# Reordered VectorE work in the phase-1 group, and filler matmuls that keep the PE busy around each image's waits

A Trainium2 kernel in raw Bass, reviewed for correctness before it was run.

## The reference

~~~python
import numpy as np
import jax
import jax.numpy as jnp
def _softmax(x, axis=-1):
    return jax.nn.softmax(x, axis=axis)
def _gelu(x):
    return jax.nn.gelu(x, approximate=True)
def _silu(x):
    return jax.nn.silu(x)
def _sigmoid(x):
    return jax.nn.sigmoid(x)
def _layernorm(x, axis=-1, eps=1e-5):
    m = jnp.mean(x, axis=axis, keepdims=True)
    v = jnp.var(x, axis=axis, keepdims=True)
    return (x - m) / jnp.sqrt(v + eps)
def _scatter_add(tgt, idx, src, axis=0):
    return tgt.at[idx].add(src)
def _segment_sum(src, seg, n):
    return jax.ops.segment_sum(src, seg, n)
kernel_name = 'mk_conv_preact_d1_conv_nchw256_46dfaa'
def setup_inputs(seed: int = 0):
    np.random.seed(seed)
    _w = jnp.asarray
    def _rec_inputs():
        import jax
        import jax.numpy as jnp
        _gk = jax.random.key(seed)
        x = -0.000125 + 0.9999 * jax.random.normal(jax.random.fold_in(_gk, 1), (8, 256, 128, 128), jnp.float32)
        return x
    x = _rec_inputs()
    def _L0_conv_setup():
        import jax, jax.numpy as jnp
        import numpy as np
        N_FEATS = 256
        N_HEAD = 8
        EPS_LN = 1e-05
        def sine_pos_embed(h, w, num_pos_feats, dtype=jnp.float32):
            eps = 1e-06
            scale = 2.0 * np.pi
            temperature = 10000.0
            y = (jnp.arange(1, h + 1, dtype=dtype) / (h + eps) * scale)[:, None, None]
            x = (jnp.arange(1, w + 1, dtype=dtype) / (w + eps) * scale)[None, :, None]
            dim_t = jnp.arange(num_pos_feats, dtype=dtype)
            dim_t = temperature ** (2.0 * jnp.floor(dim_t / 2.0) / num_pos_feats)
            def interleave(t):
                return jnp.stack((jnp.sin(t[..., 0::2]), jnp.cos(t[..., 1::2])), axis=-1).reshape(t.shape[:-1] + (num_pos_feats,))
            py = jnp.broadcast_to(interleave(y / dim_t), (h, w, num_pos_feats))
            px = jnp.broadcast_to(interleave(x / dim_t), (h, w, num_pos_feats))
            return jnp.concatenate((py, px), axis=-1)
        def _ln(t, g, b, eps=EPS_LN):
            mu = jnp.mean(t, axis=-1, keepdims=True)
            var = jnp.var(t, axis=-1, keepdims=True)
            return (t - mu) * jax.lax.rsqrt(var + eps) * g + b
        key = jax.random.key(seed)
        ks = jax.random.split(key, 4)
        b, c, h, w = (8, N_FEATS, 128, 128)
        d_k = c // N_HEAD
        s = 0.02
        return dict(x=jax.random.normal(ks[0], (b, c, h, w), jnp.float32), Wq=jax.random.normal(ks[1], (c, c), jnp.float32) * s, bq=jnp.zeros((c,), jnp.float32), Wk=jax.random.normal(ks[2], (c, c), jnp.float32) * s, bk=jnp.zeros((c,), jnp.float32), Wv=jax.random.normal(ks[3], (c, c), jnp.float32) * s, bv=jnp.zeros((c,), jnp.float32), gK=jnp.ones((N_HEAD, d_k), jnp.float32), bK=jnp.zeros((N_HEAD, d_k), jnp.float32), gV=jnp.ones((N_HEAD, d_k), jnp.float32), bV=jnp.zeros((N_HEAD, d_k), jnp.float32), g_ln=jnp.ones((c,), jnp.float32), b_ln=jnp.zeros((c,), jnp.float32))
    _L0_conv_all = _L0_conv_setup()
    _L0_conv_in = {k: v for k, v in _L0_conv_all.items() if k in ('Wq', 'bq', 'Wk', 'bk', 'Wv', 'bv', 'gK', 'bK', 'gV', 'bV', 'g_ln', 'b_ln', )}
    del _L0_conv_all
    return {
        "x": x,
        "L0_conv_Wq": _L0_conv_in["Wq"],
        "L0_conv_bq": _L0_conv_in["bq"],
        "L0_conv_Wk": _L0_conv_in["Wk"],
        "L0_conv_bk": _L0_conv_in["bk"],
        "L0_conv_Wv": _L0_conv_in["Wv"],
        "L0_conv_bv": _L0_conv_in["bv"],
        "L0_conv_gK": _L0_conv_in["gK"],
        "L0_conv_bK": _L0_conv_in["bK"],
        "L0_conv_gV": _L0_conv_in["gV"],
        "L0_conv_bV": _L0_conv_in["bV"],
        "L0_conv_g_ln": _L0_conv_in["g_ln"],
        "L0_conv_b_ln": _L0_conv_in["b_ln"],
    }
def reference(x, L0_conv_Wq, L0_conv_bq, L0_conv_Wk, L0_conv_bk, L0_conv_Wv, L0_conv_bv, L0_conv_gK, L0_conv_bK, L0_conv_gV, L0_conv_bV, L0_conv_g_ln, L0_conv_b_ln):
    import jax
    import jax.numpy as jnp
    def _L0_conv_ref(x, Wq, bq, Wk, bk, Wv, bv, gK, bK, gV, bV, g_ln, b_ln):
        import jax, jax.numpy as jnp
        import numpy as np
        N_FEATS = 256
        N_HEAD = 8
        EPS_LN = 1e-05
        def sine_pos_embed(h, w, num_pos_feats, dtype=jnp.float32):
            eps = 1e-06
            scale = 2.0 * np.pi
            temperature = 10000.0
            y = (jnp.arange(1, h + 1, dtype=dtype) / (h + eps) * scale)[:, None, None]
            x = (jnp.arange(1, w + 1, dtype=dtype) / (w + eps) * scale)[None, :, None]
            dim_t = jnp.arange(num_pos_feats, dtype=dtype)
            dim_t = temperature ** (2.0 * jnp.floor(dim_t / 2.0) / num_pos_feats)
            def interleave(t):
                return jnp.stack((jnp.sin(t[..., 0::2]), jnp.cos(t[..., 1::2])), axis=-1).reshape(t.shape[:-1] + (num_pos_feats,))
            py = jnp.broadcast_to(interleave(y / dim_t), (h, w, num_pos_feats))
            px = jnp.broadcast_to(interleave(x / dim_t), (h, w, num_pos_feats))
            return jnp.concatenate((py, px), axis=-1)
        def _ln(t, g, b, eps=EPS_LN):
            mu = jnp.mean(t, axis=-1, keepdims=True)
            var = jnp.var(t, axis=-1, keepdims=True)
            return (t - mu) * jax.lax.rsqrt(var + eps) * g + b
        b, c, h, w = x.shape
        d_k = c // N_HEAD
        n = h * w
        pos = sine_pos_embed(h, w, c // 2, dtype=x.dtype).reshape(1, n, c)
        xs = jnp.transpose(x, (0, 2, 3, 1)).reshape(b, n, c)
        qk_in = xs + pos
        def proj(t, W, bias):
            return (t @ W.T + bias).reshape(b, n, N_HEAD, d_k).transpose(0, 2, 1, 3)
        q = proj(qk_in, Wq, bq)
        k = proj(qk_in, Wk, bk)
        v = proj(xs, Wv, bv)
        k = _ln(k, gK[None, :, None, :], bK[None, :, None, :])
        v = _ln(v, gV[None, :, None, :], bV[None, :, None, :])
        scores = jnp.einsum('bhnd,bhne->bhde', k, v) / n
        out = jnp.einsum('bhnd,bhde->bhne', q, scores)
        out = out.transpose(0, 2, 1, 3).reshape(b, n, c)
        out = out + out
        out = _ln(out, g_ln, b_ln)
        return jnp.transpose(out.reshape(b, h, w, c), (0, 3, 1, 2))
    def _gn(v, G=32, eps=1e-5):
        B_, C_, H_, W_ = v.shape
        g = v.reshape(B_, G, C_ // G, H_, W_)
        m = jnp.mean(g, axis=(2, 3, 4), keepdims=True)
        s = jnp.var(g, axis=(2, 3, 4), keepdims=True)
        return ((g - m) / jnp.sqrt(s + eps)).reshape(v.shape)
    def _ln_c(v, eps=1e-6):
        m = jnp.mean(v, axis=1, keepdims=True)
        s = jnp.var(v, axis=1, keepdims=True)
        return (v - m) / jnp.sqrt(s + eps)
    def _ln_t(v, eps=1e-5):
        m = jnp.mean(v, axis=-1, keepdims=True)
        s = jnp.var(v, axis=-1, keepdims=True)
        return (v - m) / jnp.sqrt(s + eps)
    def _to_tokens(v):
        B_, C_, H_, W_ = v.shape
        return v.reshape(B_, C_, H_ * W_).transpose(0, 2, 1)
    def _from_tokens(t, like):
        B_, C_, H_, W_ = like.shape
        return t.transpose(0, 2, 1).reshape(B_, C_, H_, W_)
    x = x + _L0_conv_ref(_gn(x), L0_conv_Wq, L0_conv_bq, L0_conv_Wk, L0_conv_bk, L0_conv_Wv, L0_conv_bv, L0_conv_gK, L0_conv_bK, L0_conv_gV, L0_conv_bV, L0_conv_g_ln, L0_conv_b_ln)
    return x
_drawn_inputs = setup_inputs
def setup_inputs(seed=0):
    import zlib
    import numpy as np
    out = dict(_drawn_inputs(seed))
    spreads = {'L0_conv_bq': (0.0, 0.1),
     'L0_conv_bk': (0.0, 0.1),
     'L0_conv_bv': (0.0, 0.1),
     'L0_conv_gK': (1.0, 0.2),
     'L0_conv_bK': (0.0, 0.1),
     'L0_conv_gV': (1.0, 0.2),
     'L0_conv_bV': (0.0, 0.1),
     'L0_conv_g_ln': (1.0, 0.2),
     'L0_conv_b_ln': (0.0, 0.1)}
    factors = {}
    for name, (base, spread) in spreads.items():
        noise = np.random.default_rng([zlib.crc32(name.encode()), seed]).standard_normal(out[name].shape)
        drawn = base * np.exp(spread * noise) if base else spread * noise
        out[name] = jnp.asarray(drawn.astype(out[name].dtype))
    for name, factor in factors.items():
        out[name] = (out[name] * factor).astype(out[name].dtype)
    return out
~~~

## The kernel before

This version passed the check below.

Parts that the change does not touch are left out, as marked.

~~~python
from contextlib import ExitStack
import concourse.bass as bass
from concourse import mybir
ALU = mybir.AluOpType
ACT = mybir.ActivationFunctionType
F32 = mybir.dt.float32
F16 = mybir.dt.float16
AX = mybir.AxisListType
P = 128
B = 8
C = 256
CH = C // P
W = 128
ROWS = 128
NPIX = ROWS * W
HEADS = 8
DK = C // HEADS
HPC = HEADS // CH
GTILES = 4
GPIX = GTILES * W
GROUPS = ROWS // GTILES
PAIRS = 2 * GROUPS
SPARE = 4
SLOTS = GROUPS + SPARE
NGROUPS = B * GROUPS
HALF = ROWS // 2
EPS = 1e-5
KVR = 4
VROW = C + 1 + C + 1
WBOUND = 64.0
MBOUND = 32768.0
CONSTS = [("ident", P), ("blk8", P), ("pos", 2 * P), ("lrot", P), ("lone", P), ("mask", P), ("sel", HALF), ("ones", P)]
CAT = {}
# ... lines 34 to 37 left out
NCONST = _at
NKEPT = CAT["pos"][1]
def slots_from(eng, n0, step):
    found = {}
    def slot(j):
        a = j - j % step
        if a not in found:
            found[a] = eng.snap((n0 + a) % SLOTS)
        return found[a] + j % step
# ... lines 47 to 58 left out
def build(nc, x, Wq, bq, Wk, bk, Wv, bv, gK, bK, gV, bV, g_ln, b_ln, consts, y):
    with ExitStack() as ctx:
        def sb(name, shape, dt=F32):
            return ctx.enter_context(nc.sbuf_tensor(name, shape, dt))
        def sem(name):
            return ctx.enter_context(nc.semaphore(name))
        xr = sb("x_ring", [P, SLOTS, CH, GPIX])
        wkv_hi = sb("wkv_hi", [P, CH, 2 * C], F16)
        wkv_lo = sb("wkv_lo", [P, CH, 2 * C], F16)
        rowpart = sb("rowpart", [P, 2, C], F16)
# ... lines 69 to 110 left out
        TEMP_SLOT = SLOTS - 12
# ... lines 112 to 129 left out
        ps = ctx.enter_context(nc.psum_tensor("ps", [P, 8, 512], F32))
        kv_ps = [ps[:, 2 * i:2 * i + 2, :] for i in range(2)]
        o_ps = [ps[:, 2 * i:2 * i + 2, :].rearrange("p a (t c) -> p (a t) c", t=2) for i in range(2)]
        s_ps = [ps[:, 4 + j, 0:P + 1] for j in range(CH)]
        t_ps = [ps[:, 4 + 2 * i:6 + 2 * i, :] for i in range(2)]
        def const(name):
            a, b_ = CAT[name]
# ... lines 137 to 189 left out
        def wait_parts_free(eng, b, phase, g):
            if phase == 0:
                if not (isinstance(g, int) and g < 2):
                    eng.wait_ge(kv_proj, PAIRS * b + 2 * g - 2)
            elif isinstance(g, int) and g < 2:
                eng.wait_ge(kv_proj, PAIRS * b + PAIRS)
            else:
                eng.wait_ge(o_ready, GROUPS * b + g - 1)
        block = ctx.enter_context(nc.Block())
        @block.sync
        def _(sp):
            def load(n, q):
                if not isinstance(n, int) or n >= 4:
                    sp.wait_ge(loaded[q], (n - q) // 4 * 16)
                sp.dma_start(in_ring(n % SLOTS), dram_group(x_dram, n)).then_inc(loaded[q], 16)
# ... lines 205 to 222 left out
            for i, src in enumerate((gK.rearrange("h d -> (h d)"), bK.rearrange("h d -> (h d)"), bq, g_ln, b_ln)):
                sp.dma_start(cols[:, i, :], src.rearrange("(j p) -> p j", p=P), allow_slow_non_contiguous=True
                             ).then_inc(params_loaded, 16)
            for n in range(SLOTS):
# ... lines 227 to 241 left out
        def _(dve):
# ... lines 243 to 257 left out
            dve.wait_ge(setup_pe, 1)
            link(dve.tensor_copy(wt, ps[:, 0:CH, :]))
            wt_h = wt.rearrange("p c (h d) -> p c h d", d=DK)
            hm = small[:, 0:32].rearrange("p (c h) -> p c h", c=CH)
# ... lines 262 to 273 left out
            def absmax(col, src):
                return dve.tensor_reduce(small[:, col:col + 1], src, AX.XY, ALU.max, apply_absolute_value=True)
            absmax(0, wc)
            absmax(1, wq_in)
# ... lines 278 to 298 left out
            link(dve.tensor_scalar(bias_c, bias_c, small[:, 22:23], None, ALU.mult))
            dve.tensor_copy(wkv_hi[:], wc).then_inc(wc_ready, 1)
            dve.wait_ge(wc_ready, 1)
            link(dve.tensor_tensor(wkv_lo[:], wc, wkv_hi[:], ALU.subtract))
            for j in range(CH):
                ins = dve.tensor_scalar(lone_g[:, j, :], const("lone"), cols[:, 1, j:j + 1], None, ALU.mult)
# ... lines 305 to 312 left out
            dve.wait_ge(setup_pe, 2)
            dve.tensor_tensor(kv_add[:, 0:C], ps[:, 2, 0:C], bias_c[:, 0:C], ALU.add)
            dve.tensor_copy(kv_add[:, C:2 * C], bias_c[:, C:2 * C])
            for h in range(2):
                dve.tensor_copy(rowpart[0:HALF, h, :], ps[0:HALF, 3 + h, 0:C])
                link(dve.tensor_copy(sq[0][HALF:P, h * C:h * C + C // 2].bitcast(F16), ps[HALF:P, 3 + h, 0:C]))
                link(dve.tensor_tensor(rowpart[HALF:P, h, :], ps[HALF:P, 3 + h, 0:C],
                                       sq[0][HALF:P, h * C:h * C + C // 2].bitcast(F16), ALU.subtract))
            dve.wait_ge(setup_pe, 3)
            for j in range(CH):
                dve.tensor_scalar(wql[:, j, :], ps[:, 5 + j, 0:C], small[:, 24:25], None, ALU.mult)
                ins = dve.tensor_scalar(bql[:, j, :], ps[:, 5 + j, C:C + P], small[:, 24:25], None, ALU.mult)
            link(ins)
            dve.drain().then_inc(ring_free, 1)
# ... lines 327 to 330 left out
                    dst = [stats[:, c, g, :] for c in range(CH)]
                else:
                    dst = [stats[:, c, bass.ds(g, 1), :].rearrange("p a s -> p (a s)") for c in range(CH)]
                dve.wait_ge(loaded[h], 16 * (GROUPS // 4 * b + k) + 16)
                return lambda c: dve.bn_stats(dst[c], xg[:, c, :]).then_inc(stats_done, 1)
            def all_stats(b, k, h, s):
                chunk_stats = group_stats(b, k, h, s)
                for c in range(CH):
                    chunk_stats(c)
            def group_norm(b):
                G = 8
                dve.wait_ge(stats_done, CH * GROUPS * b + CH * GROUPS)
                dve.memset(mmean[:, 3:4], 0.0)
                for c in range(CH):
                    ins = dve.bn_aggr(mv[:, c, :], stats[:, c].rearrange("p g s -> p (g s)"))
                ins.then_inc(gn_dve, 1)
                dve.wait_ge(gn_pe, 2 * b + 1)
                dve.tensor_copy(gmean[:], ps[:, 0, 0:CH]).then_inc(gn_dve, 1)
                dve.wait_ge(gn_dve, G * b + 2)
                dve.tensor_tensor(gdev[:], mv[:, :, 0], gmean[:], ALU.subtract).then_inc(gn_dve, 1)
                dve.wait_ge(gn_dve, G * b + 3)
                dve.tensor_tensor(gsq[:], gdev[:], gdev[:], ALU.mult).then_inc(gn_dve, 1)
                dve.wait_ge(gn_dve, G * b + 4)
                dve.tensor_tensor(gvar[:], gsq[:], mv[:, :, 1], ALU.add).then_inc(gn_dve, 1)
                dve.wait_ge(gn_act, b + 1)
                dve.reciprocal(grstd[:], gstd[:]).then_inc(gn_dve, 1)
                dve.wait_ge(gn_dve, G * b + 6)
            def group_shift(b):
                G = 8
                dve.scalar_tensor_tensor(gshift[:], gmean[:], -1.0, grstd[:], ALU.mult, ALU.mult).then_inc(gn_dve, 1)
                dve.wait_ge(kv_free, b + 1)
                dve.wait_ge(gn_dve, G * b + 7)
                for c in range(CH):
                    ins = dve.tensor_scalar(posb[:, c, :], pos[:, c, :], gshift[:, c:c + 1], None, ALU.add)
                ins.then_inc(gn_dve, 1)
                dve.wait_ge(gn_dve, G * b + 8)
            def normalise(b, g, par, s):
                H = 2 * GROUPS * b + g
                if not (isinstance(g, int) and g < 2):
                    dve.wait_ge(hi_ready, H - 1)
                xg = in_ring(s)
                for c in range(CH):
                    ins = dve.tensor_scalar(u[par][:, c, :], xg[:, c, :], gmean[:, c:c + 1], grstd[:, c:c + 1],
                                            ALU.subtract, ALU.mult)
                ins.then_inc(u_ready, 1)
            def low_part(b, g, par):
                H = 2 * GROUPS * b + g
                dve.wait_ge(hi_ready, H + 1)
                wait_parts_free(dve, b, 0, g)
                dve.tensor_tensor(lo[par][:], u[par][:], hi[par][:], ALU.subtract).then_inc(lo_ready, 1)
            def evacuate(b, p, q):
                Pn = PAIRS * b + p
                dve.wait_ge(kv_proj, Pn + 1)
                if not (isinstance(p, int) and p < KVR):
                    dve.wait_ge(scored, Pn - KVR + 1)
                dst = kv[q][:].rearrange("p t (a c) -> p t a c", a=2)[:, :, :, 0:C]
                src = kv_ps[q % 2].rearrange("p t (a c) -> p t a c", a=2)
                add = kv_add[:].rearrange("p (a c) -> p a c", a=2).unsqueeze(1).broadcast_to([P, 2, 2, C])
                dve.tensor_tensor(dst, src, add, ALU.add).then_inc(kv_evac, 1)
            def sum_squares(b, p, q):
                Pn = PAIRS * b + p
                dve.wait_ge(squared, Pn + 1)
                dve.tensor_reduce(ssum[:, q, :], sq[q % 2][:].rearrange("p (h d) -> p h d", d=DK),
                                  AX.X, ALU.add).then_inc(summed, 1)
            def inverse_std(b, p, q):
                Pn = PAIRS * b + p
                dve.wait_ge(std_ready, Pn + 1)
                dve.reciprocal(rstd[:, q, :], std[:, q, :]).then_inc(rstd_ready, 1)
            def phase1_group(b, g, par, slot):
                p, q = 2 * g, 2 * par
                first, last = ends(g)
                if last:
                    evacuate(b, p, q)
                    inverse_std(b, p - 2, (q + 2) % 4)
                    sum_squares(b, p - 1, (q + 3) % 4)
                    inverse_std(b, p - 1, (q + 3) % 4)
                    sum_squares(b, p, q)
                    inverse_std(b, p, q)
                    evacuate(b, p + 1, q + 1)
                    sum_squares(b, p + 1, q + 1)
                    inverse_std(b, p + 1, q + 1)
                    scale_v(b, p + 1, q + 1)
                    return
                normalise(b, g + 1, 1 - par, slot(1))
                evacuate(b, p, q)
                if not first:
                    inverse_std(b, p - 2, (q + 2) % 4)
                low_part(b, g + 1, 1 - par)
                if not first:
                    sum_squares(b, p - 1, (q + 3) % 4)
                evacuate(b, p + 1, q + 1)
                if not first:
                    inverse_std(b, p - 1, (q + 3) % 4)
                sum_squares(b, p, q)
            def scale_v(b, p, q):
                dve.wait_ge(rstd_ready, PAIRS * b + p + 1)
                v = kv[q][:, :, C + 1:2 * C + 1].rearrange("p t (h d) -> p t h d", d=DK)
                r = rstd[:, q, :].rearrange("p (t a h) -> p t a h", t=2, a=2)
                dve.tensor_tensor(v, v, r[:, :, 1, :].unsqueeze(3).broadcast_to([P, 2, HEADS, DK]), ALU.mult
                                  ).then_inc(last_v_scaled, 1)
            def mix(b, meanwhile):
                N = 6
                dve.wait_ge(sums_done, b + 1)
                for j in range(CH):
                    v0, one = (1, 0) if j == 0 else (0, P)
                    dve.tensor_tensor(s_gain[:, j, :], s_ps[j][:, v0:v0 + P], gvm[:, j, :], ALU.mult)
                    ins = dve.tensor_copy(mmean[:, j:j + 1], s_ps[j][:, one:one + 1])
                ins.then_inc(mix_dve, 1)
                dve.wait_ge(mix_dve, N * b + 1)
                for j in range(CH):
                    ins = dve.scalar_tensor_tensor(sprime[:, j, :], bvm[:, j, :], mmean[:, j:j + 1], s_gain[:, j, :],
                                                   ALU.mult, ALU.add)
                ins.then_inc(mix_dve, 1)
                meanwhile()
                dve.wait_ge(mix_pe, b + 1)
                m_ps = ps[:, 0:3, 0:C]
                dve.tensor_reduce(mmean[:, 0:3], m_ps, AX.X, ALU.add).then_inc(mix_dve, 1)
                dve.wait_ge(mix_dve, N * b + 3)
                for i in range(3):
                    ins = dve.scalar_tensor_tensor(m_cent[:, i, :], mmean[:, i:i + 1].broadcast_to([P, C]), -1.0 / C,
                                                   m_ps[:, i, :], ALU.mult, ALU.add)
                ins.then_inc(mix_dve, 1)
                dve.wait_ge(mix_dve, N * b + 4)
                dve.tensor_copy(m_hi[:, 0:2, :], m_cent[:, 0:2, :])
                dve.tensor_copy(m_hi[0:1, 2, :], m_cent[0:1, 2, :])
                dve.tensor_copy(bias_hi[32:33, :],
                                m_cent[32:33, 2, :]).then_inc(mix_dve, 1)
                dve.wait_ge(mix_dve, N * b + 5)
                dve.tensor_tensor(m_lo[:], m_cent[:, 0:2, :], m_hi[:, 0:2, :], ALU.subtract)
                dve.tensor_tensor(m_hi[32:33, 2, :], m_cent[32:33, 2, :],
                                  bias_hi[32:33, :],
                                  ALU.subtract).then_inc(mix_dve, 1)
                dve.wait_ge(mix_dve, N * b + 6)
            def with_positions(b, g, par, s, between=lambda: None):
                H = 2 * GROUPS * b + GROUPS + g
                xg = in_ring(s)
                row = bass.ds(g * GTILES, GTILES)
                add0 = posb[:, 0, row].unsqueeze(2).broadcast_to([P, GTILES, W])
                add1 = posb[:, 1, :].unsqueeze(1).broadcast_to([P, GTILES, W])
                dve.wait_ge(lo_ready, H - 1)
                for c, add in ((0, add0), (1, add1)):
                    if c == 1:
                        between()
                    ins = dve.scalar_tensor_tensor(u[par][:, c, :].rearrange("p (r w) -> p r w", w=W),
                                                   xg[:, c, :].rearrange("p (r w) -> p r w", w=W),
                                                   grstd[:, c:c + 1], add, ALU.mult, ALU.add)
                ins.then_inc(u_ready, 1)
            def out_stats(b, g, par, between):
                Gn = GROUPS * b + g
                dve.wait_ge(o_ready, Gn + 1)
                for t in range(GTILES):
                    ins = dve.bn_stats(obn[:, par, t, :], o_ps[par][:, t, :])
                ins.then_inc(obn_ready, 1)
                between()
                dve.wait_ge(obn_ready, Gn + 1)
                dve.memset(mmean[:, 3:4], 0.0)
                for t in range(GTILES):
                    ins = dve.bn_aggr(omv[:, par, t, :], obn[:, par, t, :])
                ins.then_inc(ovar_ready, 1)
            def out_rstd(b, g, par):
                Gn = GROUPS * b + g
                dve.wait_ge(ostd_ready, Gn + 1)
                dve.reciprocal(orstd[:, par, :], ostd[:, par, :]).then_inc(orstd_ready, 1)
            def phase2_four(b, it, more, first=False, last=False):
                slot = slots_from(dve, GROUPS * b + 4 * it, 4)
                for h in range(4):
                    g = 4 * it + h
                    stat = more and not (first and h < 2)
                    if stat:
                        k, r = (it - 1, h + 2) if h < 2 else (it, h - 2)
                        s = slot(GROUPS + h - 2)
                        chunk_stats = group_stats(b + 1, k, r, s)
                        out_stats(b, g, h % 2, lambda: chunk_stats(0))
                        chunk_stats(1)
                    else:
                        out_stats(b, g, h % 2, lambda: None)
                    if last and h >= 1:
# ... lines 508 to 510 left out
            def image(b, more):
# ... lines 512 to 520 left out
                with_positions(b, 2, 0, first_three[2])
                phase2_four(b, 0, more, first=True)
                with dve.Fori(1, GROUPS // 4 - 1) as it:
                    phase2_four(b, it, more)
                phase2_four(b, GROUPS // 4 - 1, more, last=True)
                if more:
                    slot = slots_from(dve, GROUPS * b, 4)
# ... lines 528 to 532 left out
            with dve.Fori(0, B - 1) as b:
                image(b, True)
            image(B - 1, False)
        @block.scalar
        def _(act):
            def high_part(b, phase, g, par):
                H = 2 * GROUPS * b + GROUPS * phase + g
# ... lines 540 to 542 left out
            def square(b, p, q):
                Pn = PAIRS * b + p
                act.wait_ge(kv_evac, Pn + 1)
                if not (isinstance(p, int) and p < 2):
                    act.wait_ge(summed, Pn - 1)
                act.activation(sq[q % 2][:].rearrange("p (a c) -> p a c", c=C),
                               kv[q][:].rearrange("p t (a c) -> p (t a) c", a=2)[:, :, 0:C],
                               ACT.Square).then_inc(squared, 1)
            def ones_in_k(b, p, q):
                Pn = PAIRS * b + p
                act.wait_ge(squared, Pn + 1)
                k31 = kv[q][:, :, 0:C].rearrange("p t (h d) -> p t h d", d=DK)[:, :, :, DK - 1]
                act.copy(k31, eps[:, 3:4].unsqueeze(1).broadcast_to([P, 2, HEADS])).then_inc(k_ones, 1)
            def kv_std(b, p, q):
                Pn = PAIRS * b + p
                act.wait_ge(summed, Pn + 1)
                act.activation(std[:, q, :], ssum[:, q, :], ACT.Sqrt, bias=eps[:, 1:2], scale=1.0 / DK).then_inc(std_ready, 1)
            def phase1_group(b, g, par, slot):
                p, q = 2 * g, 2 * par
                first, last = ends(g)
                if not last:
                    high_part(b, 0, g + 1, 1 - par)
                square(b, p, q)
                if not first:
                    kv_std(b, p - 1, (q + 3) % 4)
                ones_in_k(b, p, q)
                if last:
                    kv_std(b, p, q)
                square(b, p + 1, q + 1)
                if not last:
                    kv_std(b, p, q)
                ones_in_k(b, p + 1, q + 1)
            def normalise_out(b, g, par):
# ... lines 576 to 578 left out
                act.wait_ge(orstd_ready, Gn + 1)
                if not (isinstance(g, int) and g < 2):
                    act.wait_ge(t_ready, Gn - 1)
                for t in range(GTILES):
                    ins = act.activation(z[par][:, t, :], o_ps[par][:, t, :], ACT.Copy, scale=orstd[:, par, t:t + 1])
                ins.then_inc(z_ready, 1)
            def gain_bias(b, g, par):
                Gn = GROUPS * b + g
                act.wait_ge(t_ready, Gn + 1)
                if not (isinstance(g, int) and g < 2):
                    act.wait_ge(y_ready, Gn - 1)
                for c in range(CH):
# ... lines 591 to 593 left out
            def phase2_group(b, g, par, slot):
                if not (isinstance(g, int) and g >= GROUPS - 2):
                    high_part(b, 1, g + 2, par)
                if not (isinstance(g, int) and g < 2):
                    gain_bias(b, g - 2, par)
                normalise_out(b, g, par)
            with act.Fori(0, B) as b:
                act.wait_ge(gn_pe, 2 * b + 2)
                act.activation(gstd[:], ps[:, 0, 2:2 + CH], ACT.Sqrt, bias=eps[:, 0:1]).then_inc(gn_act, 1)
                high_part(b, 0, 0, 0)
                sweep(act, phase1_group, b)
                kv_std(b, PAIRS - 1, 3)
                high_part(b, 1, 0, 0)
                high_part(b, 1, 1, 1)
                sweep(act, phase2_group, b, head=4)
                gain_bias(b, GROUPS - 2, 0)
                gain_bias(b, GROUPS - 1, 1)
        @block.gpsimd
        def _(pool):
            pool.wait_ge(max_ready, 1)
            pool.partition_all_reduce(max_all[:], max_in[:], P, bass.bass_isa.ReduceOp.max).then_inc(setup_pool, 1)
            def scale_pair(b, p, q):
                Pn = PAIRS * b + p
                pool.wait_ge(rstd_ready, Pn + 1)
                r = rstd[:, q, :].rearrange("p (t a h) -> p t a h", t=2, a=2)
                k = kv[q][:, :, 0:C].rearrange("p t (h d) -> p t h d", d=DK)[:, :, :, 0:DK - 1]
                ins = pool.tensor_tensor(k, k, r[:, :, 0, :].unsqueeze(3).broadcast_to([P, 2, HEADS, DK - 1]), ALU.mult)
                if not (isinstance(p, int) and p == PAIRS - 1):
                    v = kv[q][:, :, C + 1:2 * C + 1].rearrange("p t (h d) -> p t h d", d=DK)
                    ins = pool.tensor_tensor(v, v, r[:, :, 1, :].unsqueeze(3).broadcast_to([P, 2, HEADS, DK]), ALU.mult)
                ins.then_inc(scaled, 1)
            def low_part(b, g, par):
                H = 2 * GROUPS * b + GROUPS + g
                pool.wait_ge(hi_ready, H + 1)
                wait_parts_free(pool, b, 1, g)
                pool.tensor_tensor(lo[par][:], u[par][:], hi[par][:], ALU.subtract).then_inc(lo_ready, 1)
            def residual(b, g, par, s):
                Gn = GROUPS * b + g
                pool.wait_ge(w_ready, Gn + 1)
                xg = in_ring(s)
                pool.tensor_tensor(xg, xg, wout[par], ALU.add).then_inc(y_ready, 1)
            def phase2_group(b, g, par, slot):
                if not (isinstance(g, int) and g >= GROUPS - 2):
                    low_part(b, g + 2, par)
                if not (isinstance(g, int) and g < 2):
                    residual(b, g - 2, par, slot(-2))
            def ones_beside_v():
                one = eps[:, 3:4].unsqueeze(1).broadcast_to([P, 4, 1])
                for i in range(2):
                    ins = pool.tensor_tensor(kv[i][:].rearrange("p t (a c) -> p (t a) c", a=2)[:, :, C:C + 1],
                                             one, one, ALU.mult)
                ins.then_inc(kv_free, 1)
            with pool.Fori(0, B) as b:
                for q in range(4):
                    scale_pair(b, q, q)
                with pool.Fori(1, PAIRS // 4 - 1) as i:
                    for q in range(4):
                        scale_pair(b, 4 * i + q, q)
                for q in range(4):
                    scale_pair(b, PAIRS - 4 + q, q)
                low_part(b, 0, 0)
                low_part(b, 1, 1)
                sweep(pool, phase2_group, b)
                slot = slots_from(pool, GROUPS * b, 2)
                residual(b, GROUPS - 2, 0, slot(GROUPS - 2))
                residual(b, GROUPS - 1, 1, slot(GROUPS - 1))
                pool.wait_ge(y_ready, GROUPS * b + GROUPS)
                ones_beside_v()
        @block.tensor
        def _(pe):
            pe.wait_ge(params_loaded, 16 * 14)
            for c in range(CH):
                for i, w in enumerate((wk_in, wv_in)):
                    for j in range(CH):
                        mm = pe.transpose(ps[:, c, i * C + j * P:i * C + (j + 1) * P], w[:, j, c * P:(c + 1) * P], ident)
            mm.then_inc(setup_pe, 1)
            pe.wait_ge(wc_ready, 1)
            pe.matmul(ps[:, 2, 0:C], pos[:, 1, :], wc[:, 1, 0:C], start=True, stop=True)
            for h in range(2):
                for d in range(2):
                    mm = pe.matmul(ps[d * HALF:(d + 1) * HALF, 3 + h, 0:C], pos[:, 0, h * HALF:(h + 1) * HALF],
                                   wc[:, 0, 0:C], start=True, stop=True)
            mm.then_inc(setup_pe, 1)
            pe.wait_ge(lmat_ready, 1)
            for j in range(CH):
                pe.matmul(ps[:, 5 + j, 0:C], lmat[:, j, :], wq_in[:, j, :], start=True, stop=True)
                mm = pe.matmul(ps[:, 5 + j, C:C + P], lmat[:, j, :], bq_rep[:, j, :], start=True, stop=True)
            mm.then_inc(setup_pe, 1)
            def project(t, par, out, sel_at, half):
                px = slice(t * W, (t + 1) * W)
                if isinstance(sel_at, int):
                    s, r = sel[:, sel_at:sel_at + 1], rowpart[:, half, :]
                else:
                    s = sel[:, bass.ds(sel_at, 1)]
                    r = rowpart[:, bass.ds(half, 1), :].rearrange("p a c -> p (a c)")
                pe.matmul(out, hi[par][:, 0, px], wkv_hi[:, 0, :], start=True, stop=False)
                pe.matmul(out, hi[par][:, 0, px], wkv_lo[:, 0, :], start=False, stop=False)
                pe.matmul(out[:, 0:C], s.broadcast_to([P, P]), r, start=False, stop=False, skip_group_check=True)
                pe.matmul(out, lo[par][:, 0, px], wkv_hi[:, 0, :], start=False, stop=False)
                pe.matmul(out, hi[par][:, 1, px], wkv_hi[:, 1, :], start=False, stop=False)
                pe.matmul(out, hi[par][:, 1, px], wkv_lo[:, 1, :], start=False, stop=False)
                return pe.matmul(out, lo[par][:, 1, px], wkv_hi[:, 1, :], start=False, stop=True)
            def project_pair(b, g, h, par, sel_at, half):
                Pn = PAIRS * b + 2 * g + h
                H = 2 * GROUPS * b + g
                if h == 0:
                    pe.wait_ge(lo_ready, H + 1)
                if not (isinstance(g, int) and g == 0):
                    pe.wait_ge(kv_evac, Pn - 1)
                for t in range(2):
                    mm = project(2 * h + t, par, kv_ps[h][:, t, :], sel_at + 2 * h + t, half)
                mm.then_inc(kv_proj, 1)
            def scores(b, p, q):
                Pn = PAIRS * b + p
                pe.wait_ge(scaled, Pn + 1)
                if isinstance(p, int) and p == PAIRS - 1:
                    pe.wait_ge(last_v_scaled, b + 1)
                pe.wait_ge(k_ones, Pn + 1)
                for t in range(2):
                    for j in range(CH):
                        v0 = C + j * (P + 1)
                        mm = pe.matmul(s_ps[j], kv[q][:, t, j * P:(j + 1) * P], kv[q][:, t, v0:v0 + P + 1],
                                       start=False, stop=False, skip_group_check=True)
                mm.then_inc(scored, 1)
            def phase1_group(b, g, par, slot):
                q = 2 * par
                score = not (isinstance(g, int) and g < 2)
                if score:
                    scores(b, 2 * g - 4, q)
                sel_at, half = (GTILES * g) % HALF, (GTILES * g) // HALF
                if not isinstance(g, int):
                    sel_at, half = pe.snap(sel_at), pe.snap(half)
                project_pair(b, g, 0, par, sel_at, half)
                if score:
                    scores(b, 2 * g - 3, q + 1)
                project_pair(b, g, 1, par, sel_at, half)
                if isinstance(g, int) and g == 1:
                    pe.wait_ge(kv_free, b + 1)
                    for j in range(CH):
                        pe.matmul(s_ps[j], zero16[:, 0:P], zero16[:], start=True, stop=False, skip_group_check=True)
            def project_out(b, g, par):
                H = 2 * GROUPS * b + GROUPS + g
                Gn = GROUPS * b + g
                pe.wait_ge(lo_ready, H + 1)
                if not (isinstance(g, int) and g < 2):
                    pe.wait_ge(z_ready, Gn - 1)
                for t in range(GTILES):
                    px = slice(t * W, (t + 1) * W)
                    out = o_ps[par][:, t, :]
                    first = True
                    for c in range(CH):
                        for st, m in ((hi, m_hi), (hi, m_lo), (lo, m_hi)):
                            pe.matmul(out, st[par][:, c, px], m[:, c, :], start=first, stop=False)
                            first = False
                    mm = pe.matmul(out, ones_hl[:], m_hi[:, 2, :], start=False, stop=True)
                mm.then_inc(o_ready, 1)
                return mm
            def transpose_back(b, g, par):
                Gn = GROUPS * b + g
                pe.wait_ge(z_ready, Gn + 1)
                if not (isinstance(g, int) and g < 2):
                    pe.wait_ge(w_ready, Gn - 1)
                for t in range(GTILES):
                    for c in range(CH):
                        mm = pe.transpose(t_ps[par][:, c, t * W:(t + 1) * W], z[par][:, t, c * P:(c + 1) * P], ident)
                mm.then_inc(t_ready, 1)
            def phase2_group(b, g, par, slot):
                project_out(b, g, par)
                if not (isinstance(g, int) and g < 2):
                    transpose_back(b, g - 2, par)
            with pe.Fori(0, B) as b:
                pe.wait_ge(gn_dve, 8 * b + 1)
                pe.matmul(ps[:, 0, 0:CH], const("blk8"), mv[:, :, 0], start=True, stop=True).then_inc(gn_pe, 1)
                pe.wait_ge(gn_dve, 8 * b + 5)
                pe.matmul(ps[:, 0, 2:2 + CH], const("blk8"), gvar[:], start=True, stop=True).then_inc(gn_pe, 1)
                sweep(pe, phase1_group, b)
                for p in range(PAIRS - 4, PAIRS):
                    scores(b, p, p % 4)
                for j in range(CH):
                    mm = pe.matmul(s_ps[j], zero16[:, 0:P], zero16[:], start=False, stop=True, skip_group_check=True)
                mm.then_inc(sums_done, 1)
                pe.wait_ge(mix_dve, 6 * b + 2)
                for m in range(3):
                    for j in range(CH):
                        st = wql[:, j, m * P:(m + 1) * P] if m < 2 else bql[:, j, :]
                        mm = pe.matmul(ps[:, m, j * P:(j + 1) * P], st, sprime[:, j, :], start=True, stop=True)
                mm.then_inc(mix_pe, 1)
                pe.wait_ge(mix_dve, 6 * b + 6)
                sweep(pe, phase2_group, b, head=4)
                transpose_back(b, GROUPS - 2, 0)
                transpose_back(b, GROUPS - 1, 1)
def _constants():
    import numpy as np
    f = np.float32
    out = np.zeros((P, NCONST), f)
    def put(name, a):
        out[:, CAT[name][0]:CAT[name][1]] = a
    put("ident", np.eye(P, dtype=f))
    same = np.kron(np.eye(P // DK, dtype=f), np.ones((DK, DK), f))
    put("mask", same)
    put("blk8", np.kron(np.eye(P // 8, dtype=f), np.full((8, 8), 0.125, f)))
    rot = np.eye(DK, dtype=f)
    rot[DK - 1, :] = -1
    rot[:, DK - 1] = 0
    one = np.zeros((DK, DK), f)
    one[:, DK - 1] = 1
    put("lrot", np.kron(np.eye(P // DK, dtype=f), rot))
    put("lone", np.kron(np.eye(P // DK, dtype=f), one))
    half = C // 2
    t = (np.arange(1, W + 1, dtype=f) / f(W + 1e-6) * f(2.0 * np.pi)).astype(f)
    dim = np.arange(half, dtype=f)
    dim = (f(10000.0) ** (f(2.0) * np.floor(dim / f(2.0)) / f(half))).astype(f)
    a = (t[None, :] / dim[:, None]).astype(f)
    feat = np.where(np.arange(half)[:, None] % 2 == 0, np.sin(a), np.cos(a)).astype(f)
    put("pos", np.concatenate([feat, feat], axis=1))
    p = np.arange(P)
    put("sel", (p[:, None] % HALF == np.arange(HALF)[None, :]).astype(f))
    put("ones", np.repeat(((p == 0) | (p == 32)).astype(f)[:, None], P, axis=1))
    return out
_INS = ["x", "L0_conv_Wq", "L0_conv_bq", "L0_conv_Wk", "L0_conv_bk", "L0_conv_Wv", "L0_conv_bv", "L0_conv_gK",
        "L0_conv_bK", "L0_conv_gV", "L0_conv_bV", "L0_conv_g_ln", "L0_conv_b_ln"]
def kernel(**inputs):
    import numpy as _np
    import concourse.bacc as _bacc
    from concourse import mybir as _mybir
    from concourse.bass_utils import run_bass_kernel_spmd as _run
    nc = _bacc.Bacc("TRN2", target_bir_lowering=False, num_devices=1)
    arrays, args = {}, []
    for name in _INS:
        a = _np.ascontiguousarray(inputs[name])
        arrays[f"in_{name}_dram"] = a
        args.append(nc.dram_tensor(f"in_{name}_dram", a.shape, _mybir.dt.from_np(a.dtype), kind="ExternalInput").ap())
    arrays["consts_dram"] = _constants()
    args.append(nc.dram_tensor("consts_dram", (P, NCONST), _mybir.dt.float32, kind="ExternalInput").ap())
    args.append(nc.dram_tensor("out_0_dram", (B, C, ROWS, W), _mybir.dt.float32, kind="ExternalOutput").ap())
    build(nc, *args)
    r = _run(nc, [arrays], core_ids=[0])
    return r.results[0]["out_0_dram"]
~~~

## The change

The change shortens phase 1 by having VectorE finish the inverse standard deviations and sums of squares of earlier pairs sooner, so that GpSimd can scale and TensorE can score them earlier. It also adds `keep_clock`, which issues throwaway fp16 matmuls of `wkv_hi` into a PSUM bank that is idle at that point. These run around the group-norm, final-score and mix waits, so the PE array does not drop to its half-rate clock there. Nothing reads the filler results.

~~~diff
--- before.py
+++ after.py
@@ -411,17 +411,17 @@
                     inverse_std(b, p + 1, q + 1)
                     scale_v(b, p + 1, q + 1)
                     return
                 normalise(b, g + 1, 1 - par, slot(1))
+                if not first:
+                    inverse_std(b, p - 2, (q + 2) % 4)
                 evacuate(b, p, q)
                 if not first:
-                    inverse_std(b, p - 2, (q + 2) % 4)
+                    sum_squares(b, p - 1, (q + 3) % 4)
                 low_part(b, g + 1, 1 - par)
                 if not first:
-                    sum_squares(b, p - 1, (q + 3) % 4)
+                    inverse_std(b, p - 1, (q + 3) % 4)
                 evacuate(b, p + 1, q + 1)
-                if not first:
-                    inverse_std(b, p - 1, (q + 3) % 4)
                 sum_squares(b, p, q)
             def scale_v(b, p, q):
                 dve.wait_ge(rstd_ready, PAIRS * b + p + 1)
                 v = kv[q][:, :, C + 1:2 * C + 1].rearrange("p t (h d) -> p t h d", d=DK)
@@ -678,8 +678,11 @@
             for j in range(CH):
                 pe.matmul(ps[:, 5 + j, 0:C], lmat[:, j, :], wq_in[:, j, :], start=True, stop=True)
                 mm = pe.matmul(ps[:, 5 + j, C:C + P], lmat[:, j, :], bq_rep[:, j, :], start=True, stop=True)
             mm.then_inc(setup_pe, 1)
+            def keep_clock(n, bank):
+                for _ in range(n):
+                    pe.matmul(ps[:, bank, :], wkv_hi[:, 0, 0:P], wkv_hi[:, 0, :], start=True, stop=True)
             def project(t, par, out, sel_at, half):
                 px = slice(t * W, (t + 1) * W)
                 if isinstance(sel_at, int):
                     s, r = sel[:, sel_at:sel_at + 1], rowpart[:, half, :]
@@ -761,24 +764,31 @@
                 project_out(b, g, par)
                 if not (isinstance(g, int) and g < 2):
                     transpose_back(b, g - 2, par)
             with pe.Fori(0, B) as b:
+                keep_clock(8, 3)
                 pe.wait_ge(gn_dve, 8 * b + 1)
                 pe.matmul(ps[:, 0, 0:CH], const("blk8"), mv[:, :, 0], start=True, stop=True).then_inc(gn_pe, 1)
+                keep_clock(4, 3)
                 pe.wait_ge(gn_dve, 8 * b + 5)
                 pe.matmul(ps[:, 0, 2:2 + CH], const("blk8"), gvar[:], start=True, stop=True).then_inc(gn_pe, 1)
+                keep_clock(18, 3)
                 sweep(pe, phase1_group, b)
                 for p in range(PAIRS - 4, PAIRS):
                     scores(b, p, p % 4)
+                    if p < PAIRS - 1:
+                        keep_clock(4, 7)
                 for j in range(CH):
                     mm = pe.matmul(s_ps[j], zero16[:, 0:P], zero16[:], start=False, stop=True, skip_group_check=True)
                 mm.then_inc(sums_done, 1)
+                keep_clock(9, 7)
                 pe.wait_ge(mix_dve, 6 * b + 2)
                 for m in range(3):
                     for j in range(CH):
                         st = wql[:, j, m * P:(m + 1) * P] if m < 2 else bql[:, j, :]
                         mm = pe.matmul(ps[:, m, j * P:(j + 1) * P], st, sprime[:, j, :], start=True, stop=True)
                 mm.then_inc(mix_pe, 1)
+                keep_clock(14, 7)
                 pe.wait_ge(mix_dve, 6 * b + 6)
                 sweep(pe, phase2_group, b, head=4)
                 transpose_back(b, GROUPS - 2, 0)
                 transpose_back(b, GROUPS - 1, 1)
~~~

## The check

The check is the build for the chip, then a run in the instruction-level simulator with its race detector on. The run must end, and the outputs must be finite and agree with the reference within bounds. The ways it can end:

A. it passes
B. a data race: two accesses to the same memory (SBUF, PSUM or DRAM) that nothing orders, a PSUM bank conflict among them
C. a semaphore race: a wait that different increments can meet, or an increment or clear that is not ordered with a wait and can change what the wait sees
D. deadlock or hang: instructions wait on each other for ever, whether the build finds the cycle, the simulator stops, or the run times out
E. NaN or inf turns up in an output or on the way
F. wrong values: finite, but they differ from the reference by more than the check allows
G. a read of memory that was never written or still holds another tile's data, or an access out of bounds
H. the build refuses the kernel: no space, an operand or instruction that the hardware rules do not allow, or a check of the builder such as low-precision accumulation
I. the chip stops the program with an error

## The review, before the run

**Bank map.** `kv_ps` and `o_ps` use banks 0-1 and 2-3. `s_ps` uses 4 and 5, and `t_ps` uses 4-5 and 6-7. Setup writes banks 0-1 (transposes), 2, 3 and 4 (`ps[..., 3 + h, 0:C]`), and 5 and 6 (`5 + j`). The filler overwrites all 128 partitions and all 512 columns of bank 3 or bank 7.

**`keep_clock(8, 3)` at the top of the image loop, trips b ≥ 1.** Bank 3 was last read as `o_ps[1]` by `bn_stats` on VectorE and `normalise_out` on ScalarE. The previous trip ends in `transpose_back(b, GROUPS - 1, 1)`, which waits `z_ready` for the last group. That increment follows ScalarE's read. Through `orstd_ready` it also follows VectorE's read. This is safe.

**The same call, trip 0.** This is the place that deserves the least trust.
- Setup leaves the row-part products in banks 3 and 4. VectorE reads bank 3 after `dve.wait_ge(setup_pe, 2)`, in `dve.tensor_copy(rowpart[0:HALF, h, :], ps[0:HALF, 3 + h, 0:C])` and the two instructions on `ps[HALF:P, 3 + h, 0:C]`, with h = 0.
- PE's only wait after those products is `pe.wait_ge(lmat_ready, 1)`. It then issues four matmuls into banks 5 and 6, the third `setup_pe` increment, and now the filler.
- `lmat_ready` must be raised in the omitted VectorE lines before `dve.wait_ge(setup_pe, 2)`. The visible lines from there to `dve.wait_ge(setup_pe, 3)` do not raise it, and VectorE needs PE's third increment to pass that second wait. So `lmat_ready` precedes the bank 3 reads and cannot order them before the filler.
- The old first instruction of the loop, `pe.wait_ge(gn_dve, 8 * b + 1)`, supplied that order, because VectorE raises `gn_dve` only after finishing setup. The eight new matmuls stand in front of it.
- Timing is close as well. PE has four short matmuls between `lmat_ready` and the filler. VectorE has the bank 2 add, a copy and the `rowpart` work. Overlap would be an engine conflict in one bank, which the Trainium skill's PSUM page says is not arbitrated. If PE came first, `rowpart` would hold filler.

**The other bank 3 fillers.** `keep_clock(4, 3)` and `keep_clock(18, 3)` come after the `gn_dve` waits, so VectorE has left setup. Banks 0 and 3 are distinct, so the `gmean` and `gstd` reads are untouched. The next real write of bank 3 is `project` with `start=True` on the same engine.

**Bank 7.** Setup does not use it. Its previous reader is ScalarE's `gain_bias` of the preceding image. PE passed `kv_free >= b + 1` in group 1, and that follows `y_ready` and `w_ready` for the whole preceding image. The next use is `transpose_back` for g = 1, in PE order. The open score sums sit in banks 4 and 5, so a filler with `start=True` does not clear their bits.

**Filler operands.** `wkv_hi` is complete before `wc_ready`, which PE waited for. The shapes [128,128] and [128,512] in fp16 give [128,512] fp32, exactly one bank.

**VectorE reorder, deadlock.**
- `inverse_std(p-2)` needs `kv_std(p-2)`. That depends on `evacuate(p-1)` and `sum_squares(p-2)`, both from the previous group.
- `sum_squares(p-1)` needs `square(p-1)`, also from the previous group.
- `low_part(g+1)` needs `high_part(g+1)`, whose input `normalise` comes first.
- `inverse_std(p-1)` needs ScalarE to pass `square(p)` and then `kv_std(p-1)`. `evacuate(p)` and `sum_squares(p-1)` now precede it.
- `evacuate(p+1)` needs `scores(p-3)`, whose `inverse_std(p-3)` ran in the previous group.
- No cycle appears, and every semaphore still rises in pair order.

**VectorE reorder, reuse.** `inverse_std(p-2)` overwrites the `rstd` slot of pair p-6. `evacuate(p-2)` already waited `scored >= p-5`, which implies GpSimd finished that slot. Pair p-5 closes the same way through `evacuate(p-1)`. The `sq`, `ssum` and `std` rings keep their waits. The first and last groups reach the same end state as before.

**Numerics.** These are unchanged if the order holds.

Chances: A 7%, B 85%, C 1%, D 2%, E 0.5%, F 3%, G 0.5%, H 0.5%, I 0.5%.

Forecast: B

## The result

The version failed with a data race.

~~~text
PsumBankConflict: PSUM bank conflict (core 0): PE WRITE(ps) and the earlier DVE READ(ps) both use PSUM bank 3, partitions 0-31, and nothing orders them: the earlier instruction is DVE instruction #58 and engine PE is only synchronized with DVE instructions through #55. Two engines may not access one 2048-byte PSUM bank within the same 32-partition quadrant at the same time, reads included and whether or not their bytes overlap (here partitions 0-63 on DVE and 0-127 on PE): the bank is one single-ported RAM per partition and the hardware does not arbitrate. On trn2 the NEFF runs to completion and NRT reports TRAINIUM_NC_ERROR_TYPE_PSUM_COLLISION (NRT_EXEC_COMPLETED_WITH_ERR, code 1004), a colliding read can return corrupted data and a colliding Activation or DVE write is mostly dropped; measured for every pairing of a PE write, an Activation read or write and a DVE read or write in one block, clean across quadrants and across banks. Order the two with a semaphore wait, or put them on different banks. (neuron-cc's scheduler fences such pairs, in a pass concourse does not run; Tile serializes the accesses to each PSUM bank.)
Prior Instruction I-523 : DVE TensorCopy out=[dt.float16@rowpart_set:[[512, 64], [1, 256]]] in=[dt.float32@ps_set+1536:[[4096, 64], [1, 256]]] 
Current Instruction I-3069 :  PE Matmult out=[dt.float32@ps_set+1536:[[4096, 128], [1, 512]]] in=[dt.float16@wkv_hi_set:[[1024, 128], [1, 512]], dt.float16@wkv_hi_set:[[1024, 128], [1, 128]]] start_tensor_calc=True stop_tensor_calc=True tile_size=(128, 128) tile_position=(0, 0) 
~~~

## The repair

A later version passed the same check. Against the failing version:

~~~diff
--- before.py
+++ after.py
@@ -758,18 +758,19 @@
                     pe.wait_ge(w_ready, Gn - 1)
                 for t in range(GTILES):
                     for c in range(CH):
                         mm = pe.transpose(t_ps[par][:, c, t * W:(t + 1) * W], z[par][:, t, c * P:(c + 1) * P], ident)
                 mm.then_inc(t_ready, 1)
             def phase2_group(b, g, par, slot):
                 project_out(b, g, par)
                 if not (isinstance(g, int) and g < 2):
                     transpose_back(b, g - 2, par)
+            pe.wait_ge(ring_free, 1)
             with pe.Fori(0, B) as b:
                 keep_clock(8, 3)
                 pe.wait_ge(gn_dve, 8 * b + 1)
                 pe.matmul(ps[:, 0, 0:CH], const("blk8"), mv[:, :, 0], start=True, stop=True).then_inc(gn_pe, 1)
                 keep_clock(4, 3)
                 pe.wait_ge(gn_dve, 8 * b + 5)
                 pe.matmul(ps[:, 0, 2:2 + CH], const("blk8"), gvar[:], start=True, stop=True).then_inc(gn_pe, 1)
                 keep_clock(18, 3)
                 sweep(pe, phase1_group, b)
~~~

## Why

**The fault.** The filler `keep_clock(8, 3)` was placed at the top of the PE's image loop, in front of `pe.wait_ge(gn_dve, 8 * b + 1)`. It writes all of bank 3 from PE. On the first trip nothing orders that write after VectorE's setup reads of bank 3.

**Order of events.**
1. PE writes the row-part products into banks 3 and 4 and raises `setup_pe` to 2.
2. PE waits only for `pe.wait_ge(lmat_ready, 1)`. It then issues four matmuls into banks 5 and 6 and raises `setup_pe` to 3.
3. VectorE, behind `dve.wait_ge(setup_pe, 2)`, runs two instructions for `kv_add`. It then runs `dve.tensor_copy(rowpart[0:HALF, h, :], ps[0:HALF, 3 + h, 0:C])`.
4. PE goes straight on into the loop and writes bank 3 with the filler.

`lmat_ready` cannot follow the reads in step 3. VectorE needs `setup_pe` at 3 to pass its next setup wait, PE gives that only after `lmat_ready`, and no visible VectorE line between the two waits raises it.

**The message matches.** The prior instruction reads `ps_set+1536`, and 1536 = 3 × 512, so it is bank 3. It reads 64 partitions and 256 columns and writes `rowpart_set` at offset 0. That is the copy with h = 0.

The current instruction is a matmul of `wkv_hi` by itself into 128 × 512 elements at the same offset, with start and stop both true. That is the body of `keep_clock` with bank 3. "PE is only synchronized with DVE instructions through #55", while the read is #58. If waits are not numbered, #56 and #57 are the two `kv_add` instructions.

Only the first filler call on the first trip fits. Every later bank 3 filler stands behind a `gn_dve` wait, and VectorE raises `gn_dve` after setup. Before the change that same wait was the first thing in the loop, so it held PE back.

**The repair.** `pe.wait_ge(ring_free, 1)` stands once before the loop. VectorE raises `ring_free` with `dve.drain().then_inc(ring_free, 1)`, after its last visible setup read of PSUM. All the bank 3 reads, the upper-half ones included, are therefore finished before the first filler. VectorE reaches the drain with `setup_pe` at 3, which PE has already raised, so no cycle arises.

This is a cure and does not merely silence the check: it adds the missing order. Later trips need nothing more, because PE's wait on `z_ready` for the last group already follows the `o_ps[1]` reads.

**Not involved.** The VectorE reordering in `phase1_group` and every other `keep_clock` call are the same in the version that passed.

**Not settled.** The left-out line that raises `lmat_ready` is not shown. The message does not say whether the accesses overlapped in simulated time, nor whether `rowpart` would have held wrong values. Moving `keep_clock(8, 3)` to an untouched bank on the first trip is an alternative that was not run.

## On a chip

It can do harm on a chip. If the two accesses overlap, the tool message and the Trainium skill's PSUM page say that the hardware does not arbitrate, that the run ends with code 1004, and that the read can return wrong data; the code adds that a filler finishing before the copy would leave filler products in the h = 0 part of `rowpart`, which `project` uses for the groups with `half` 0. Whether the timing on a chip brings them together was not run.

## The review in hindsight

The review was right in both letter and place. The step that decided it was asking, for the first trip alone, what the displaced wait had ordered: "The old first instruction of the loop, `pe.wait_ge(gn_dve, 8 * b + 1)`, supplied that order". It also showed that the only remaining wait, `lmat_ready`, must come before the bank 3 reads, since VectorE needs PE's third `setup_pe` increment to go on.

That `lmat_ready` is raised by VectorE was inferred, because its line is left out. The message's "through #55" against #58 agrees with the inference.

It also treated the later trips separately and closed them through `z_ready`. The repair bears this out: with one wait before the loop the kernel passed the check.

## What to carry to other kernels

When instructions are put in front of an existing wait, ask what that wait ordered besides the data it was named for, and check the first loop trip against the setup code as well as one trip against the next. A throwaway matmul whose result nobody reads is still a write to its PSUM bank, and it needs order against every other engine's access to that bank and quadrant. If the order is missing only on entry to the loop, consider one wait before the loop, and check that its semaphore is raised by the completion of the last setup access or of a later compute instruction of the same engine, or by a drain behind it, and that no other engine's access to the bank is left out.
